# A change to a kernel

A Trainium2 kernel in raw Bass. Each change is traced through the code before it is run; then its result is given, and at the end why.

## The inputs

From the reference program:

~~~python
kernel_name = 'mk_gnn_resnorm_d1_gnn_r8_823984'
_drawn_inputs = setup_inputs
def setup_inputs(seed: int=0):
    np.random.seed(seed)
    _w = jnp.asarray
    def _rec_inputs():
        import jax
        import jax.numpy as jnp
        _gk = jax.random.key(seed)
        x = -0.000202 + 1 * jax.random.normal(jax.random.fold_in(_gk, 1), (6250, 128), jnp.float32)
        src = jax.random.randint(jax.random.fold_in(_gk, 2), (100000,), 0, 6250, jnp.int32)
        dst = jax.random.randint(jax.random.fold_in(_gk, 3), (100000,), 0, 6250, jnp.int32)
        _o = jnp.argsort(dst, stable=True)
        src = src[_o]
        dst = dst[_o]
        edge_attr_128 = -8.16379e-05 + 0.999858 * jax.random.normal(jax.random.fold_in(_gk, 12), (100000, 128), jnp.float32)
        return (x, src, dst, edge_attr_128)
    x, src, dst, edge_attr_128 = _rec_inputs()
    def _L0_gnn_setup():
        import jax, jax.numpy as jnp
        import numpy as np
        N_NODES = 6250
        N_EDGES = 100000
        D = 128
        RRELU_SLOPE = (1.0 / 8.0 + 1.0 / 3.0) / 2.0
        def _layer(h, edge_feats, src, dst, deg, iso, Wn, Ws, Wi, num_nodes):
            msg = (h[src] + edge_feats) @ Wn.T
            agg = jax.ops.segment_sum(msg, dst, num_segments=num_nodes)
            agg = agg / jnp.maximum(deg, 1.0)[:, None]
            self_msg = jnp.where(iso[:, None], h @ Wi.T, h @ Ws.T)
            x = agg + self_msg
            return jnp.where(x >= 0, x, RRELU_SLOPE * x)
        key = jax.random.key(seed)
        ks = jax.random.split(key, 10)
        s = 1.0 / np.sqrt(D)
        return {'node_feats': jax.random.normal(ks[0], (N_NODES, D), dtype=jnp.float32), 'edge_feats': jax.random.normal(ks[1], (N_EDGES, D), dtype=jnp.float32), 'src': jax.random.randint(ks[2], (N_EDGES,), 0, N_NODES, dtype=jnp.int32), 'dst': jax.random.randint(ks[3], (N_EDGES,), 0, N_NODES, dtype=jnp.int32), 'Wn0': jax.random.uniform(ks[4], (D, D), jnp.float32, -s, s), 'Ws0': jax.random.uniform(ks[5], (D, D), jnp.float32, -s, s), 'Wi0': jax.random.uniform(ks[6], (D, D), jnp.float32, -s, s), 'Wn1': jax.random.uniform(ks[7], (D, D), jnp.float32, -s, s), 'Ws1': jax.random.uniform(ks[8], (D, D), jnp.float32, -s, s), 'Wi1': jax.random.uniform(ks[9], (D, D), jnp.float32, -s, s)}
    _L0_gnn_all = _L0_gnn_setup()
    _L0_gnn_in = {k: v for k, v in _L0_gnn_all.items() if k in ('Wn0', 'Ws0', 'Wi0', 'Wn1', 'Ws1', 'Wi1')}
    del _L0_gnn_all
    return {'x': x, 'src': src, 'dst': dst, 'edge_attr_128': edge_attr_128, 'L0_gnn_Wn0': _L0_gnn_in['Wn0'], 'L0_gnn_Ws0': _L0_gnn_in['Ws0'], 'L0_gnn_Wi0': _L0_gnn_in['Wi0'], 'L0_gnn_Wn1': _L0_gnn_in['Wn1'], 'L0_gnn_Ws1': _L0_gnn_in['Ws1'], 'L0_gnn_Wi1': _L0_gnn_in['Wi1']}
def setup_inputs(seed=0):
    import zlib
    import numpy as np
    out = dict(_drawn_inputs(seed))
    spreads = {}
    factors = {}
    for name, (base, spread) in spreads.items():
        noise = np.random.default_rng([zlib.crc32(name.encode()), seed]).standard_normal(out[name].shape)
        drawn = base * np.exp(spread * noise) if base else spread * noise
        out[name] = jnp.asarray(drawn.astype(out[name].dtype))
    for name, factor in factors.items():
        out[name] = (out[name] * factor).astype(out[name].dtype)
    return out
~~~

## The kernel

This version passes the check below. Parts that the changes do not touch are left out, as marked.

~~~python
import concourse.bass as bass
from concourse import mybir
from contextlib import ExitStack
def gnn_resnorm_kernel(nc, x_rows, x_cols, src, dst, edges, wn0, ws0, wi0, wn1, ws1, wi1, out):
    f32, i32, i16 = mybir.dt.float32, mybir.dt.int32, mybir.dt.int16
    bf16, f16 = mybir.dt.bfloat16, mybir.dt.float16
    ALU, ACT, AX = mybir.AluOpType, mybir.ActivationFunctionType, mybir.AxisListType
    EPS = 1e-5
    SLOPE = (1.0 / 8.0 + 1.0 / 3.0) / 2.0
    P = 128
    D = x_rows.shape[1]
    N = out.shape[0]
    SRC_TILES = -(-N // P)
    COLS = x_rows.shape[0]
    TRIO = 3 * P
    TRIOS = COLS // TRIO
    CHUNKS = src.shape[1]
    SUB = 4
    SLOTS = 4
    GC = SUB * SLOTS
    GROUPS = CHUNKS // GC
    STEPS = GROUPS // 3
    SC = 3 * GC
    W = 64
    PAIRS = GC // 2
    WP = 24
    CODES = SRC_TILES * WP
    BANKS = 3
    PIECE = CODES // BANKS
# ... lines 30 to 37 left out
    assert COLS == TRIOS * TRIO and PIECE <= 512 and CHUNKS % GENERAL == 0
    ORDER = [("gather", SUB * j, j) for j in range(SLOTS)]
    for j in range(SLOTS):
        ORDER += [("count", GC + SUB * j, j), ("gather", 2 * GC + SUB * j, j)]
    SW = len(ORDER)
    LAST = ORDER[:SLOTS]
    ALL_WINDOWS = GROUPS * SLOTS
    GATHERED = (2 * STEPS + 1) * SLOTS
    x_parts_rows = nc.dram_tensor("x_parts_rows", (COLS, PARTS * D), bf16, kind="Internal").ap()
    h_parts_rows = nc.dram_tensor("h_parts_rows", (COLS, PARTS * D), bf16, kind="Internal").ap()
    h_cols = nc.dram_tensor("h_cols", (P, COLS), f32, kind="Internal").ap()
    ctx = ExitStack()
    with ctx:
        def sb(name, shape, dt=f32):
            return ctx.enter_context(nc.sbuf_tensor(name, shape, dt))
        def sem(name):
            return ctx.enter_context(nc.semaphore(name))
        EDGE, ROW, DEG = range(3)
        sums = sb("sums", [P, 3, COLS])
        x_stage = sums[:, DEG, 0:SRC_TILES * D].rearrange("p (t d) -> p t d", d=D)
        h_parts = sb("h_parts", [P, SRC_TILES, PARTS, D], bf16)
        counts = sb("counts", [P, PAIRS, CODES], bf16)
        tables = counts[:, :, :].rearrange("p a b -> p (a b)").bitcast(f32)
        TABLES = tables.shape[1] // CHUNKS
        dst_f, dst_raw, scratch_a, scratch_b, first_dst, src_raw = (
            tables[:, i * CHUNKS:(i + 1) * CHUNKS] for i in range(TABLES))
# ... lines 64 to 70 stand in the diff
        pair_i = sb("pair_i", [1, STEPS, PAIRS], i32)
        bad = sb("bad", [P, 1])
        general = sb("general", [1, 1], i32)
        ones = sb("ones", [P, P])
        ones_b = sb("ones_b", [P, P], bf16)
        zeros = sb("zeros", [P, TRIO], bf16)
        column = sb("column", [P, P], bf16)
        codes = sb("codes", [P, CODES], f16)
        ident = sb("ident", [P, P])
        idx = sb("idx", [P, GC], i32)
        rows = sb("rows", [P, GC, PARTS * D], bf16)
        feats = sb("feats", [P, RING * SUB, D])
        feats_rest = sb("feats_rest", [P, RING * SUB, D])
        feats_last = sb("feats_last", [P, RING * SUB, D], bf16)
# ... lines 85 to 97 stand in the diff
        row_parts = sb("row_parts", [P, 3, PARTS, D], bf16)
        turned = sb("turned", [P, TRIO])
        x_trio = turned
# ... lines 101 to 105 left out
        def bank(name, n=1):
            return ctx.enter_context(nc.psum_tensor(name, [P, n, 512], f32))
        ps_win = [bank(f"ps_win{i}") for i in range(2)]
# ... lines 109 to 115 stand in the diff
        iotas_made = sem("iotas_made")
        setup_step = sem("setup_step")
        bases_spread = sem("bases_spread")
        pairs_spread = sem("pairs_spread")
        bad_counted = sem("bad_counted")
        setup_done = sem("setup_done")
# ... lines 122 to 128 left out
        onehot_ready = {kind: sem(f"onehot_{kind}_ready") for kind in ("gather", "count")}
        rows_gathered = [sem(f"rows_gathered{j}") for j in range(SLOTS)]
        feats_loaded = [sem(f"feats_loaded{j}") for j in range(RING)]
        rest_made = sem("rest_made")
# ... lines 133 to 139 stand in the diff
        pair_added = sem("pair_added")
        pool_step = sem("pool_step")
        dve_step = sem("dve_step")
        pe_step = sem("pe_step")
        act_step = sem("act_step")
        rel_ready = sem("rel_ready")
# ... lines 146 to 159 stand in the diff
        last_part_made = sem("last_part_made")
        parts_stored = sem("parts_stored")
        h_turned = sem("h_turned")
        turned_kept = sem("turned_kept")
# ... lines 164 to 178 left out
        def at(v, n=1):
            return bass.ds(v, n)
        def zero(v):
            return isinstance(v, int) and v == 0
# ... lines 183 to 186 left out
        def windows_before(layer, s, general_path=False):
# ... lines 188 to 193 left out
        def _(sp):
# ... lines 195 to 198 left out
            sp.wait_ge(setup_step, 1)
            for r in (0, P + SRC_TILES * P):
                sp.dma_start(x_parts_rows[r:r + P, :], zeros[:, :]).then_inc(x_parts_stored, 16)
            sp.dma_start(src_raw.bitcast(i32), src[:, :]).then_inc(src_loaded, 16)
            for k, w in enumerate((wn0, ws0, wi0, wn1, ws1, wi1)):
                sp.dma_start(wts[:, k, :], w[:, :]).then_inc(wts_loaded, 16)
# ... lines 205 to 212 left out
            def load_feats(chunk, slot, n=SUB):
                sp.dma_start(feats[:, SUB * slot:SUB * slot + n, :],
                             edges[:, at(chunk, n), :]).then_inc(feats_loaded[slot], 16)
            def load_h(layer, u):
# ... lines 217 to 219 left out
                sp.dma_start(h_in[:, :], (x_cols, h_cols)[layer][:, at(u * TRIO, TRIO)]).then_inc(h_loaded, 16)
            def load_x(u):
                if not zero(u):
                    sp.wait_ge(res_made, u)
                sp.dma_start(x_trio[:, :].rearrange("p (t d) -> p t d", d=D),
                             by_tile(x_rows[at(u * TRIO, TRIO), :])).then_inc(x_loaded, 16)
            def step(s):
                for k in range(SW):
                    sp.wait_ge(window_summed, s * SW + k + 1)
# ... lines 229 to 232 left out
            sp.wait_ge(setup_done, 1)
            flag = load_flag(mybir.EngineType.SP)
            with sp.If(flag == 0):
# ... lines 236 to 240 left out
                sp.wait_ge(window_summed, STEPS * SW + 1)
                load_feats(STEPS * SC + LAST[3][1], 3 % RING)
                load_h(0, STEPS)
                sp.wait_ge(parts_stored, 16 * TRIOS)
                sp.wait_ge(turned_stored, 16 * TRIOS)
                sp.wait_ge(group_multiplied, STEPS)
# ... lines 247 to 250 left out
            with sp.Else():
                with sp.Fori(0, ROUNDS) as r:
                    sp.wait_ge(window_summed, r * TRIED + 1)
# ... lines 254 to 258 left out
                sp.wait_ge(turned_stored, 16 * TRIOS)
# ... lines 260 to 265 left out
        def _(pool):
# ... lines 267 to 274 left out
            def gather(table, n, j):
                pool.wait_ge(idx_ready, n + 1)
                pool.sem_inc(pool_step, 1)
# ... lines 278 to 281 left out
            def layers(windows, slots):
                for layer, table in enumerate((x_parts_rows, h_parts_rows)):
                    if layer == 0:
                        pool.wait_ge(x_parts_stored, 16 * (CUTS + 2))
                    else:
                        pool.wait_ge(parts_stored, 16 * TRIOS)
                    pool.sem_inc(pool_step, 1)
# ... lines 289 to 291 left out
            pool.wait_ge(setup_done, 1)
# ... lines 293 to 298 left out
        def _(dve):
            def setup(ins):
                ins.then_inc(setup_step, 1)
                done[0] += 1
                return done[0]
# ... lines 304 to 312 left out
            dve.wait_ge(setup_step, n_dst)
# ... lines 314 to 317 left out
            n_bases = setup(nc.vector.tensor_scalar(pair_f[0:1, :, :], first, float(COLS - P - WP), None, ALU.min))
            dve.wait_ge(setup_step, n_bases)
            setup(nc.vector.tensor_scalar(base_i[0:1, :], base_f[0:1, :], float(P), None, ALU.add))
            setup(nc.vector.tensor_scalar(pair_i[0:1, :, :], pair_f[0:1, :, :], float(P), None, ALU.add))
# ... lines 322 to 333 left out
            nc.vector.memset(sums[:, DEG, :], 0.0).then_inc(degrees_cleared, 1)
            dve.wait_ge(iotas_made, 4)
            setup(nc.vector.tensor_single_scalar(ident[:, :], agg[:, 0:P], 0.0, ALU.is_equal))
            dve.wait_ge(bases_spread, 1)
            dst_w = dst_f.rearrange("p (s c) -> p s c", c=SUB)
            rel_f = scratch_a.rearrange("p (s c) -> p s c", c=SUB)
            setup(nc.vector.tensor_tensor(rel_f, dst_w,
                                          ps_node[:, 0, 0:ALL_WINDOWS].unsqueeze(2).to_broadcast([P, ALL_WINDOWS, SUB]),
                                          ALU.subtract))
# ... lines 343 to 348 stand in the diff
            setup(nc.vector.tensor_tensor(scratch_b, dst_f, first_dst, ALU.is_lt))
            dve.wait_ge(setup_step, n + 1)
            setup(nc.vector.tensor_tensor(first_dst, dst_raw, scratch_b, ALU.max))
            dve.wait_ge(pairs_spread, 1)
            def of_counted(t):
                return t[:, 0:STEPS * SC].rearrange("p (s c) -> p s c", c=SC)[:, :, GC:2 * GC]
# ... lines 355 to 361 stand in the diff
            n = setup(nc.vector.tensor_tensor(rel_p.rearrange("p (q c) -> p q c", c=2),
                                              rel_p.rearrange("p (q c) -> p q c", c=2), pair_base, ALU.subtract))
            dve.wait_ge(setup_step, n)
            out_p = scratch_b[:, 0:STEPS * GC]
            n = setup(nc.vector.tensor_single_scalar(out_p, rel_p, float(WP), ALU.is_ge))
            dve.wait_ge(setup_step, n)
            n = setup(nc.vector.scalar_tensor_tensor(out_p, rel_p, 0.0, out_p, ALU.is_lt, ALU.max))
            dve.wait_ge(setup_step, n)
            n = setup(nc.vector.tensor_tensor(first_dst[:, 0:STEPS * GC], first_dst[:, 0:STEPS * GC], out_p, ALU.max))
            dve.wait_ge(setup_step, n)
            n_bad = setup(nc.vector.reduce_max(bad[:, :], first_dst, AX.X))
            dve.wait_ge(src_loaded, 16)
            src_i = src_raw.bitcast(i32)
            setup(nc.vector.tensor_scalar(src_idx[:, :], src_i, float(P), None, ALU.add))
            part_i = dst_raw.bitcast(i32)
            n = setup(nc.vector.tensor_single_scalar(part_i, src_i, 7, ALU.logical_shift_right))
            dve.wait_ge(setup_step, n)
            n = setup(nc.vector.tensor_copy(scratch_b, part_i))
            dve.wait_ge(setup_step, n)
            setup(nc.vector.tensor_single_scalar(part_i, src_i, P - 1, ALU.bitwise_and))
# ... lines 382 to 391 stand in the diff
            dve.wait_ge(bad_counted, 1)
            nc.vector.tensor_scalar(general[0:1, 0:1], ps_node[0:1, 0, 256:257], 1.0, None, ALU.min).then_inc(setup_done, 1)
            def place_indices(chunk, j):
                nc.vector.tensor_copy(idx[:, SUB * j:SUB * (j + 1)], src_idx[:, at(chunk, SUB)]).then_inc(idx_ready, 1)
            def make_onehot(kind, chunk, j):
                nc.vector.tensor_tensor(onehot[kind][:, SUB * j:SUB * (j + 1), :],
# ... lines 398 to 412 stand in the diff
                nc.vector.tensor_tensor(feats_rest[:, c, :], feats[:, c, :], upper(feats[:, c, :]),
                                        ALU.subtract).then_inc(rest_made, 1)
# ... lines 415 to 417 left out
            def add_window(layer, kind, col, ps):
                if layer:
                    what = slice(ROW, ROW + 1)
                elif kind == "gather":
                    what = slice(EDGE, DEG + 1)
                else:
                    what = slice(EDGE, DEG + 1, 2)
                s = sums[:, what, at(col, W)]
                p = ps[:, 0, 0:3 * W].rearrange("p (k w) -> p k w", w=W)[:, what, :]
                return nc.vector.tensor_tensor(s, s, p, ALU.add)
            def node_inputs(layer, u):
                n = layer * TRIOS + u
                trio = at(u * TRIO, TRIO)
                deg = sums[:, DEG, trio]
                if not zero(n):
                    dve.wait_ge(node_out, n)
# ... lines 434 to 468 stand in the diff
                    dve.wait_ge(last_part_made, u)
                nc.vector.tensor_tensor(h_rest[:, :], h_row[:, :], upper(h_row[:, :]),
                                        ALU.subtract).then_inc(h_rest_made, 1)
                dve.wait_ge(h_rest_made, u + 1)
                if not zero(u):
                    dve.wait_ge(parts_stored, 16 * u)
                nc.vector.tensor_tensor(row_parts[:, :, 2, :], h_rest[:, :].rearrange("p (t d) -> p t d", d=D),
                                        upper(h_rest[:, :]).rearrange("p (t d) -> p t d", d=D),
                                        ALU.subtract).then_inc(last_part_made, 1)
            def statistics(u):
                dve.wait_ge(h_made, TRIOS + u + 1)
                dve.wait_ge(x_loaded, 16 * (u + 1))
                if zero(u):
                    dve.wait_ge(last_part_made, TRIOS)
                else:
                    dve.wait_ge(out_stored, 16 * u)
                nc.vector.tensor_tensor(res[:, :], h_row[:, :], x_trio[:, :], ALU.add).then_inc(res_made, 1)
                dve.wait_ge(res_made, u + 1)
                for t in range(3):
                    nc.vector.bn_stats(stats[:, t, :], res[:, t * D:(t + 1) * D]).then_inc(stats_made, 1)
                dve.wait_ge(stats_made, 3 * (u + 1))
                dve.sem_inc(dve_step, 1)
                for t in range(3):
                    nc.vector.bn_aggr(mv[:, t, :], stats[:, t, :]).then_inc(mv_made, 1)
            def normalize(u):
                dve.wait_ge(std_made, u + 1)
                nc.vector.reciprocal(rstd[:, :], std[:, :]).then_inc(rstd_made, 1)
                dve.wait_ge(rstd_made, u + 1)
                dve.wait_ge(mv_made, 3 * (u + 1))
                for t in range(3):
                    r = res[:, t * D:(t + 1) * D]
                    nc.vector.tensor_scalar(r, r, mv[:, t, 0:1], rstd[:, t:t + 1],
                                            ALU.subtract, ALU.mult).then_inc(y_made, 1)
            def load_columns(table, first, n, most):
                return nc.values_load_multi_w_load_instructions(
                    table[0:1, at(first, n)], (mybir.EngineType.DVE,), min_val=P, max_val=most,
                    skip_runtime_bounds_check_because="the setup keeps the bases within the columns")[1]
            pair_base_of = pair_i[0:1, :, :].rearrange("o s q -> o (s q)")
            def step(layer, s, u=None, last=False):
                if u is not None:
# ... lines 509 to 512 left out
                    dve.wait_ge(pair_added, (layer * STEPS + s) * PAIRS)
                    node_inputs(layer, u)
                ws = order(layer, None if last else s)
                bases = load_columns(base_i, s * 3 * SLOTS, SLOTS if last else 3 * SLOTS, COLS - W)
                before = windows_before(layer, s)
                for k, (kind, chunk, j) in enumerate(ws):
                    n = before + k
                    dve.wait_ge(window_summed, n + 1)
                    if not zero(n):
# ... lines 522 to 528 stand in the diff
                            make_onehot(kind, chunk, j)
                    else:
                        ahead = s * SC + chunk + 2 * GC if chunk < GC else (s + 1) * SC + chunk - 2 * GC
                        place_indices(ahead, j)
                        make_onehot(kind, ahead, j)
                    if layer == 0 and not (last and k >= len(ws) - RING + 1):
                        uses, slot = divmod(k + RING - 1, RING)
                        cut_feats(n + RING - 1, slot, s * (SW // RING) + uses)
# ... lines 537 to 543 stand in the diff
                            cut_h(u)
                        else:
                            statistics(u)
                    if u is not None and k == 1 and layer:
                        normalize(u)
                if not last:
                    g = layer * STEPS + s
                    cols = load_columns(pair_base_of, s * PAIRS, PAIRS, COLS - WP)
                    dve.wait_ge(group_multiplied, g + 1)
                    dve.wait_ge(window_added, before + len(ws))
                    for q in range(PAIRS):
                        r = sums[:, ROW, at(cols[q], WP)]
                        if not (zero(g) and q == 0):
                            dve.wait_ge(pair_added, g * PAIRS + q)
                        nc.vector.tensor_tensor(r, r, ps_dense[:, 0, q * WP:(q + 1) * WP],
                                                ALU.add).then_inc(pair_added, 1)
# ... lines 560 to 567 left out
            def tried_round(layer, r):
                before = (layer * ROUNDS + r) * TRIED
                dve.wait_ge(window_summed, before + 1)
                dve.wait_ge(rel_ready, before + layer * ROUNDS + r + 1)
                nc.vector.tensor_copy(idx[:, 0:GENERAL], src_idx[:, at(r * GENERAL, GENERAL)]).then_inc(idx_ready, 2)
                nc.vector.tensor_scalar(rel_w[:, :], dst_f[:, at(r * GENERAL, GENERAL)], float(P), None,
                                        ALU.add).then_inc(rel_ready, 1)
# ... lines 575 to 577 left out
                with dve.Fori(0, TRIED) as w:
                    n = before + w
                    dve.wait_ge(window_summed, n + 1)
                    dve.wait_ge(rel_ready, n + layer * ROUNDS + r + 2)
                    for k in range(GENERAL):
                        last = nc.vector.tensor_scalar(onehot["gather"][:, k, :], column[:, 0:W], rel_w[:, k:k + 1],
                                                       None, ALU.is_equal)
                    last.then_inc(onehot_ready["gather"], 1)
                    dve.wait_ge(onehot_ready["gather"], n + 1)
                    nc.vector.tensor_scalar(rel_w[:, :], rel_w[:, :], float(W), None,
                                            ALU.subtract).then_inc(rel_ready, 1)
                    dve.wait_ge(window_summed, n + 2)
                    add_window(layer, "gather", w * W, ps_win[0]).then_inc(window_added, 1)
            dve.wait_ge(setup_done, 1)
            flag = load_flag(mybir.EngineType.DVE)
            with dve.If(flag == 0):
# ... lines 594 to 604 stand in the diff
                    step(layer, 0)
                    with dve.Fori(1, STEPS) as s:
                        step(layer, s, u=s - 1)
                    step(layer, STEPS, u=STEPS - 1, last=True)
                    dve.wait_ge(window_added, ALL_WINDOWS + layer * GATHERED)
                    node_trio(layer, TRIOS - 1)
                    if layer == 0:
                        dve.wait_ge(sums_cleared, TRIOS)
            with dve.Else():
                dve.sem_inc(window_summed, 1)
                dve.sem_inc(window_added, 1)
                dve.sem_inc(rel_ready, 1)
                for layer in range(2):
# ... lines 618 to 621 left out
                    with dve.Fori(1, TRIOS) as u:
                        node_trio(layer, u)
                    if layer == 0:
                        dve.wait_ge(sums_cleared, TRIOS)
        @block.scalar
        def _(act):
            for i in range(CUTS):
                t = slice(CUT * i, CUT * (i + 1))
                act.wait_ge(x_staged[i], 16)
                nc.scalar.copy(h_parts[:, t, 0, :], upper(x_stage[:, t, :])).then_inc(x_part[0], 1)
                act.wait_ge(x_rest, i + 1)
                nc.scalar.copy(h_parts[:, t, 1, :], upper(x_stage[:, t, :])).then_inc(x_part[1], 1)
            def keep_counts(layer, s, q):
                g = layer * STEPS + s
                for b in range(BANKS):
                    act.wait_ge(piece_counted, (g * PAIRS + q) * BANKS + b + 1)
                    if q == 0 and b == 0 and not zero(g):
# ... lines 639 to 650 stand in the diff
                    act.wait_ge(parts_stored, 16 * u)
                nc.scalar.copy(row_parts[:, :, 0, :],
                               upper(h_row[:, :]).rearrange("p (t d) -> p t d", d=D)).then_inc(part_copied, 1)
                act.wait_ge(h_rest_made, u + 1)
                nc.scalar.copy(row_parts[:, :, 1, :],
                               upper(h_rest[:, :]).rearrange("p (t d) -> p t d", d=D)).then_inc(part_copied, 1)
                act.wait_ge(part_copied, 2 * (u + 1))
                act.wait_ge(last_part_made, u + 1)
                act.dma_start(by_tile(h_parts_rows[at(u * TRIO, TRIO), :]),
                              row_parts[:, :, :, :].rearrange("p t k d -> p t (k d)")).then_inc(parts_stored, 16)
            def keep_turned(u):
# ... lines 662 to 668 stand in the diff
                act.wait_ge(mv_made, 3 * (u + 1))
                nc.scalar.activation(std[:, :], mv[:, :, 1], ACT.Sqrt, bias=eps[:, :]).then_inc(std_made, 1)
            def store(u, first=0, full=3, tail=0):
                act.wait_ge(y_made, 3 * (u + 1))
                act.dma_start(by_tile(out[at(u * TRIO - P + first * P, (full - first) * P), :]),
                              res[:, first * D:full * D].rearrange("p (t d) -> p t d", d=D)).then_inc(out_stored, 16)
                if tail:
                    act.dma_start(out[N - tail:N, :], res[0:tail, full * D:(full + 1) * D]).then_inc(out_stored, 16)
            def store_any(u):
                if zero(u):
                    store(u, first=1)
                elif isinstance(u, int) and u == TRIOS - 1:
                    store(u, full=1, tail=N % P)
# ... lines 682 to 693 stand in the diff
                        else:
                            root(u)
                    if q == 5:
                        if layer == 0:
# ... lines 698 to 705 stand in the diff
                else:
                    root(u)
                    store_any(u)
# ... lines 709 to 714 stand in the diff
                    with act.Fori(2, STEPS) as s:
                        step(layer, s, s - 1)
                    node_trio(layer, STEPS - 1)
                    node_trio(layer, TRIOS - 1)
            with act.Else():
                for layer in range(2):
                    node_trio(layer, 0)
                    with act.Fori(1, TRIOS - 1) as u:
                        node_trio(layer, u)
                    node_trio(layer, TRIOS - 1)
            act.wait_ge(out_stored, 16 * (TRIOS + 1))
        @block.tensor
        def _(pe):
# ... lines 728 to 734 stand in the diff
            nc.tensor.matmul(ps_node[0:1, 0, 256:257], bad[:, :], ones[:, 0:1],
                             start=True, stop=True).then_inc(bad_counted, 1)
            def sum_window(layer, kind, ps, slot, feats_slot, n=SUB):
                r0, f0 = SUB * slot, SUB * feats_slot
                parts = {
                    EDGE: lambda k: [upper(feats[:, f0 + k, :]), upper(feats_rest[:, f0 + k, :]), feats_last[:, f0 + k, :]],
                    ROW: lambda k: [rows[:, r0 + k, i * D:(i + 1) * D] for i in range(PARTS)],
                    DEG: lambda k: [ones_b[:, :]],
                }
                for what, cut in parts.items():
                    if (layer and what != ROW) or (kind == "count" and what == ROW):
                        continue
                    lefts = [(left, k) for k in range(n) for left in cut(k)]
                    for i, (left, k) in enumerate(lefts):
                        last = nc.tensor.matmul(ps[:, 0, what * W:(what + 1) * W], left, onehot[kind][:, r0 + k, :],
                                                start=(i == 0), stop=(i == len(lefts) - 1))
# ... lines 751 to 757 stand in the diff
                    for c in range(2):
                        last = nc.tensor.matmul(ps_count[:, b, 0:PIECE], is_lane[:, q % 2, c, :],
                                                is_code[:, q % 2, c, b * PIECE:(b + 1) * PIECE],
                                                start=(c == 0), stop=(c == 1))
                    last.then_inc(piece_counted, 1)
            def multiply(layer, s, i):
                g = layer * STEPS + s
                if i == 0:
# ... lines 766 to 771 stand in the diff
                    for k in range(PARTS):
                        last = nc.tensor.matmul(ps_dense[:, 0, 0:PAIRS * WP], h_parts[:, t, k, :],
                                                counts[:, :, t * WP:(t + 1) * WP],
                                                start=(t == 0 and k == 0), stop=(t == SRC_TILES - 1 and k == PARTS - 1))
                if i == CUTS - 1:
# ... lines 777 to 798 stand in the diff
                pieces = list(range(CUTS))
                for k, (kind, chunk, j) in enumerate(order(layer, None if last else s)):
                    n = before + k
                    nth = 2 * SLOTS * s + j + (0 if chunk < GC else SLOTS)
                    if kind == "gather":
                        pe.wait_ge(onehot_ready[kind], layer * GATHERED + nth + 1)
                        uses = layer * GATHERED // SLOTS + 2 * s + (0 if chunk < GC else 1)
                        pe.wait_ge(rows_gathered[j], 16 * SUB * (uses + 1))
                    else:
                        pe.wait_ge(onehot_ready[kind], s * SLOTS + j + 1)
                    if layer == 0:
                        pe.wait_ge(feats_cut, n + 1)
                    if not (isinstance(n, int) and n < 2):
                        pe.wait_ge(window_added, n - 1)
                    sum_window(layer, kind, ps_win[k % 2], j, k % RING).then_inc(window_summed, 1)
                    if last:
# ... lines 815 to 819 left out
                    if chunk < GC:
                        count_pair(layer, s, 2 * k)
                        count_pair(layer, s, 2 * k + 1)
                        if k == 0 and u is not None:
# ... lines 824 to 829 left out
            def tried_round(layer, r):
                for j in range(2):
                    if layer == 0:
                        pe.wait_ge(feats_cut, r * 2 + j + 1)
                    pe.wait_ge(rows_gathered[j], 16 * SUB * (layer * ROUNDS + r + 1))
                pe.sem_inc(pe_step, 1)
                with pe.Fori(0, TRIED) as w:
                    n = (layer * ROUNDS + r) * TRIED + w
                    pe.wait_ge(onehot_ready["gather"], n + 1)
                    pe.wait_ge(window_added, n + 1)
                    sum_window(layer, "gather", ps_win[0], 0, 0, n=GENERAL).then_inc(window_summed, 1)
            pe.wait_ge(setup_done, 1)
# ... lines 842 to 871 left out
    P, GROUP = 128, 2048
    n, e = x.shape[0], src.shape[0]
    before, after, e_pad = P, -(n + P) % (3 * P), -e % GROUP
# ... lines 875 to 882 left out
    for layer in range(2):
        for kind in "nsi":
# ... lines 885 to 895 left out
~~~

## The check

Each version is built for the chip and then run in the instruction-level simulator with its race detector on. The run must end, and the outputs must be finite and agree with the reference within bounds. A version can fail by a data race, a semaphore race, a deadlock, NaN or inf, wrong values, a read of memory that it has not written, or a refusal by the build. The simulator fills memory that was never written with NaN and refuses most reads of bytes that still belong to an earlier tile.

## Change 1, to the kernel above

~~~diff
--- before.py
+++ after.py
@@ -64,7 +64,8 @@
         src_idx = sb("src_idx", [P, CHUNKS], i16)
         rel = sb("rel", [P, (STEPS + 1) * SC], bf16)
         code = sb("code", [P, STEPS + 1, GC])
-        lane_of = sb("lane_of", [P, STEPS + 1, GC])
+        less_lane = sb("less_lane", [P, STEPS + 1, GC])
+        less_rel = sb("less_rel", [P, STEPS + 1, GC])
         base_f = sb("base_f", [1, ALL_WINDOWS])
         base_i = sb("base_i", [1, ALL_WINDOWS], i32)
         pair_f = sb("pair_f", [1, STEPS, PAIRS])
@@ -85,13 +86,18 @@
         onehot = {kind: sb(f"onehot_{kind}", [P, GC, W], bf16) for kind in ("gather", "count")}
         is_code = sb("is_code", [P, 2, 2, CODES], bf16)
         is_lane = sb("is_lane", [P, 2, 2, P], bf16)
+        lane_squares = sb("lane_squares", [P, 2 * P], bf16)
+        rel_squares = sb("rel_squares", [P, SUB * W], bf16)
         rel_w = sb("rel_w", [P, GENERAL])
         wts = sb("wts", [P, 6, D])
         agg = sb("agg", [P, TRIO])
-        degree = sb("degree", [P, TRIO])
+        deg_row = sb("deg_row", [1, TRIO])
+        deg_inv = sb("deg_inv", [P, TRIOS, 3])
+        inv_now = sb("inv_now", [P, 3])
         h_in = sb("h_in", [P, TRIO])
         h_con = sb("h_con", [P, TRIO])
-        leaked = sb("leaked", [P, TRIO])
+        mean = sb("mean", [P, TRIO])
+        total = sb("total", [P, TRIO])
         h_row = sb("h_row", [P, TRIO])
         h_rest = sb("h_rest", [P, TRIO])
         res = h_rest
@@ -109,7 +115,7 @@
         ps_count = bank("ps_count", BANKS)
         ps_dense = bank("ps_dense")
         ps_node = bank("ps_node")
-        ps_turn = bank("ps_turn")
+        ps_self = bank("ps_self")
         dst_loaded = sem("dst_loaded")
         src_loaded = sem("src_loaded")
         wts_loaded = sem("wts_loaded")
@@ -133,7 +139,10 @@
         feats_cut = sem("feats_cut")
         window_summed = sem("window_summed")
         window_added = sem("window_added")
-        pair_ready = sem("pair_ready")
+        codes_ready = sem("codes_ready")
+        lanes_squared = sem("lanes_squared")
+        lanes_ready = sem("lanes_ready")
+        rel_squared = sem("rel_squared")
         piece_counted = sem("piece_counted")
         piece_kept = sem("piece_kept")
         group_multiplied = sem("group_multiplied")
@@ -146,14 +155,16 @@
         h_loaded = sem("h_loaded")
         agg_summed = sem("agg_summed")
         con_made = sem("con_made")
+        deg_taken = sem("deg_taken")
+        deg_turned = sem("deg_turned")
         deg_clamped = sem("deg_clamped")
         deg_inverted = sem("deg_inverted")
-        factor_made = sem("factor_made")
+        mean_made = sem("mean_made")
+        total_made = sem("total_made")
         h_split = sem("h_split")
         node_in = sem("node_in")
         sums_cleared = sem("sums_cleared")
         node_out = sem("node_out")
-        leak_made = sem("leak_made")
         h_made = sem("h_made")
         part_copied = sem("part_copied")
         h_rest_made = sem("h_rest_made")
@@ -343,6 +354,11 @@
             n = setup(nc.vector.tensor_single_scalar(scratch_b, dst_f, float(N), ALU.is_lt))
             dve.wait_ge(setup_step, n)
             setup(nc.vector.tensor_copy(rel[:, 0:CHUNKS], scratch_a))
+            n = setup(nc.vector.tensor_scalar(less_rel[:, 0:STEPS, :],
+                                              scratch_a[:, 0:STEPS * SC].rearrange("p (s c) -> p s c", c=SC)[:, :, GC:2 * GC],
+                                              -1.0, None, ALU.mult))
+            dve.wait_ge(setup_step, n)
+            setup(nc.vector.tensor_copy(less_rel[:, STEPS, :], less_rel[:, 0, :]))
             n = setup(nc.vector.scalar_tensor_tensor(dst_raw, scratch_a, float(W), scratch_b, ALU.is_ge, ALU.mult))
             dve.wait_ge(setup_step, n)
             n = setup(nc.vector.scalar_tensor_tensor(dst_raw, scratch_a, 0.0, dst_raw, ALU.is_lt, ALU.max))
@@ -355,7 +371,7 @@
             def pairs(t):
                 return t.rearrange("p s (q c) -> p s q c", c=2)
             PW = STEPS * PAIRS
-            pair_base = ps_turn[:, 0, 0:PW].unsqueeze(2).to_broadcast([P, PW, 2])
+            pair_base = ps_self[:, 0, 0:PW].unsqueeze(2).to_broadcast([P, PW, 2])
             rel_p = scratch_a[:, 0:STEPS * GC]
             n = setup(nc.vector.tensor_copy(rel_p.rearrange("p (s c) -> p s c", c=GC), of_counted(dst_f)))
             dve.wait_ge(setup_step, n)
@@ -382,10 +398,10 @@
             n = setup(nc.vector.scalar_tensor_tensor(code[:, 0:STEPS, :], of_counted(scratch_b), float(WP),
                                                      rel_p.rearrange("p (s c) -> p s c", c=GC), ALU.mult, ALU.add))
             dve.wait_ge(setup_step, n)
-            n = setup(nc.vector.tensor_copy(lane_of[:, 0:STEPS, :], of_counted(part_i)))
+            n = setup(nc.vector.tensor_scalar(less_lane[:, 0:STEPS, :], of_counted(part_i), -1.0, None, ALU.mult))
             dve.wait_ge(setup_step, n)
             setup(nc.vector.tensor_copy(code[:, STEPS, :], code[:, 0, :]))
-            n = setup(nc.vector.tensor_copy(lane_of[:, STEPS, :], lane_of[:, 0, :]))
+            n = setup(nc.vector.tensor_copy(less_lane[:, STEPS, :], less_lane[:, 0, :]))
             dve.wait_ge(setup_step, n)
             setup_marks["bases"], setup_marks["bad"] = n_bases, n_bad
             dve.wait_ge(degrees_cleared, 1)
@@ -398,15 +414,13 @@
                                         column[:, 0:W].unsqueeze(1).to_broadcast([P, SUB, W]),
                                         rel[:, at(chunk, SUB)].unsqueeze(2).to_broadcast([P, SUB, W]),
                                         ALU.is_equal).then_inc(onehot_ready[kind], 1)
-            def make_pair(n, s, q):
+            def make_codes(n, s, q):
                 if not (isinstance(n, int) and n < 2):
                     dve.wait_ge(piece_counted, (n - 1) * BANKS)
                 for c in range(2):
-                    nc.vector.tensor_scalar(is_code[:, q % 2, c, :], codes[:, :], code[:, at(s), 2 * q + c],
-                                            None, ALU.is_equal)
-                    last = nc.vector.tensor_scalar(is_lane[:, q % 2, c, :], column[:, :], lane_of[:, at(s), 2 * q + c],
+                    last = nc.vector.tensor_scalar(is_code[:, q % 2, c, :], codes[:, :], code[:, at(s), 2 * q + c],
                                                    None, ALU.is_equal)
-                last.then_inc(pair_ready, 1)
+                last.then_inc(codes_ready, 1)
             def cut_feats(n, slot, uses):
                 c = slice(SUB * slot, SUB * (slot + 1))
                 dve.wait_ge(feats_loaded[slot], 16 * (uses + 1))
@@ -434,35 +448,40 @@
                 nc.vector.tensor_tensor(agg[:, :], sums[:, EDGE, trio], sums[:, ROW, trio],
                                         ALU.add).then_inc(agg_summed, 1)
                 nc.vector.tensor_single_scalar(h_con[:, :], deg, 0.0, ALU.is_gt).then_inc(con_made, 1)
-                if layer == 0:
-                    nc.vector.tensor_scalar_max(degree[:, :], deg, 1.0).then_inc(deg_clamped, 1)
-                    dve.wait_ge(deg_clamped, n + 1)
-                    nc.vector.reciprocal(degree[:, :], degree[:, :]).then_inc(deg_inverted, 1)
-                    dve.wait_ge(deg_inverted, n + 1)
-                    dve.wait_ge(con_made, n + 1)
-                    nc.vector.tensor_tensor(deg, degree[:, :], h_con[:, :], ALU.mult).then_inc(factor_made, 1)
                 dve.wait_ge(con_made, n + 1)
                 dve.wait_ge(h_loaded, 16 * (n + 1))
                 nc.vector.tensor_tensor(h_con[:, :], h_in[:, :], h_con[:, :], ALU.mult).then_inc(h_split, 1)
-                dve.wait_ge(agg_summed, n + 1)
-                if layer == 0:
-                    dve.wait_ge(factor_made, n + 1)
-                nc.vector.tensor_tensor(agg[:, :], agg[:, :], deg, ALU.mult).then_inc(node_in, 1)
                 dve.wait_ge(h_split, n + 1)
                 nc.vector.tensor_tensor(h_in[:, :], h_in[:, :], h_con[:, :], ALU.subtract).then_inc(node_in, 1)
-                if layer == 0:
-                    nc.vector.tensor_tensor(sums[:, ROW, trio], zeros[:, :], zeros[:, :],
-                                            ALU.add).then_inc(sums_cleared, 1)
+            def invert(layer, u):
+                n = layer * TRIOS + u
+                if not zero(n):
+                    dve.wait_ge(mean_made, 3 * n)
+                if layer:
+                    nc.vector.tensor_copy(inv_now[:, :], deg_inv[:, at(u), :]).then_inc(deg_inverted, 1)
+                    return
+                dve.wait_ge(deg_turned, u + 1)
+                nc.vector.tensor_scalar_max(inv_now[:, :], ps_dense[:, 0, PAIRS * WP:PAIRS * WP + 3], 1.0).then_inc(deg_clamped, 1)
+                dve.wait_ge(deg_clamped, u + 1)
+                nc.vector.reciprocal(inv_now[:, :], inv_now[:, :]).then_inc(deg_inverted, 1)
+                dve.wait_ge(deg_inverted, u + 1)
+                nc.vector.tensor_tensor(deg_inv[:, at(u), :], inv_now[:, :], zeros[:, 0:3], ALU.add)
             def activate(layer, u):
                 n = layer * TRIOS + u
+                invert(layer, u)
+                if not zero(n):
+                    dve.wait_ge(h_made, n)
+                dve.wait_ge(mean_made, 3 * (n + 1))
+                nc.vector.tensor_tensor(total[:, :], ps_self[:, 0, 0:TRIO], mean[:, :], ALU.add).then_inc(total_made, 1)
                 if layer == 0 and not zero(u):
                     dve.wait_ge(part_copied, 2 * u)
                     dve.wait_ge(h_turned, u)
                 elif layer and zero(u):
                     dve.wait_ge(part_copied, 2 * TRIOS)
                     dve.wait_ge(h_turned, TRIOS)
-                dve.wait_ge(leak_made, n + 1)
-                nc.vector.tensor_tensor(h_row[:, :], ps_node[:, 0, 0:TRIO], leaked[:, :], ALU.max).then_inc(h_made, 1)
+                dve.wait_ge(total_made, n + 1)
+                nc.vector.scalar_tensor_tensor(h_row[:, :], total[:, :], SLOPE, total[:, :],
+                                               ALU.mult, ALU.max).then_inc(h_made, 1)
             def cut_h(u):
                 dve.wait_ge(h_made, u + 1)
                 if not zero(u):
@@ -522,7 +541,7 @@
                         dve.wait_ge(window_added, n)
                     add_window(layer, kind, bases[chunk // SUB], ps_win[k % 2]).then_inc(window_added, 1)
                     if kind == "count":
-                        make_onehot(kind, (s + 1) * SC + chunk, j)
+                        pass
                     elif last:
                         if layer == 0:
                             place_indices(chunk, j)
@@ -537,7 +556,7 @@
                     if chunk < GC and not last:
                         for q in (2 * k + 2, 2 * k + 3):
                             m = (layer * STEPS + s) * PAIRS + q
-                            make_pair(m, s + q // PAIRS, q % PAIRS)
+                            make_codes(m, s + q // PAIRS, q % PAIRS)
                     if u is not None and k == 0:
                         activate(layer, u)
                         if layer == 0:
@@ -594,11 +613,8 @@
                 for kind, chunk, j in LAST:
                     place_indices(chunk, j)
                     make_onehot(kind, chunk, j)
-                for kind, chunk, j in ORDER:
-                    if kind == "count":
-                        make_onehot(kind, chunk, j)
                 for q in range(2):
-                    make_pair(q, 0, q)
+                    make_codes(q, 0, q)
                 for k in range(RING - 1):
                     cut_feats(k, k, 0)
                 for layer in range(2):
@@ -639,12 +655,46 @@
                         act.wait_ge(group_multiplied, g)
                     nc.scalar.copy(counts[:, q, b * PIECE:(b + 1) * PIECE],
                                    ps_count[:, b, 0:PIECE]).then_inc(piece_kept, 1)
-            def leak(layer, u):
+            def make_lanes(n, s, q):
+                if not zero(n):
+                    act.wait_ge(lanes_ready, n)
+                act.wait_ge(setup_done, 1)
+                act.sem_inc(act_step, 1)
+                for c in range(2):
+                    nc.scalar.activation(lane_squares[:, c * P:(c + 1) * P], column[:, :], ACT.Square,
+                                         bias=less_lane[:, at(s), 2 * q + c]).then_inc(lanes_squared, 1)
+                act.wait_ge(lanes_squared, 2 * (n + 1))
+                nc.scalar.activation(is_lane[:, q % 2, :, :].rearrange("p c l -> p (c l)"), lane_squares[:, :], ACT.Relu,
+                                     bias=ones[:, 0:1], scale=-2.0).then_inc(lanes_ready, 1)
+            def make_onehot(n, s, j):
+                if not (isinstance(n, int) and n < SLOTS):
+                    act.wait_ge(window_summed, (s - 1) * SW + SLOTS + 2 * j + 1)
+                if not zero(n):
+                    act.wait_ge(onehot_ready["count"], n)
+                act.sem_inc(act_step, 1)
+                for c in range(SUB):
+                    nc.scalar.activation(rel_squares[:, c * W:(c + 1) * W], column[:, 0:W], ACT.Square,
+                                         bias=less_rel[:, at(s), SUB * j + c]).then_inc(rel_squared, 1)
+                act.wait_ge(rel_squared, SUB * (n + 1))
+                nc.scalar.activation(onehot["count"][:, SUB * j:SUB * (j + 1), :].rearrange("p c w -> p (c w)"),
+                                     rel_squares[:, :], ACT.Relu, bias=ones[:, 0:1], scale=-2.0
+                                     ).then_inc(onehot_ready["count"], 1)
+            def take_degree(u):
+                if not zero(u):
+                    act.wait_ge(deg_turned, u)
+                act.wait_ge(agg_summed, u + 1)
+                act.sem_inc(act_step, 1)
+                nc.scalar.copy(deg_row[0:1, :], sums[0:1, DEG, at(u * TRIO, TRIO)]).then_inc(deg_taken, 1)
+                nc.scalar.copy(sums[:, ROW, at(u * TRIO, TRIO)], zeros[:, :]).then_inc(sums_cleared, 1)
+            def scale(layer, u):
                 n = layer * TRIOS + u
                 act.wait_ge(node_out, n + 1)
+                act.wait_ge(deg_inverted, n + 1)
                 if not zero(n):
-                    act.wait_ge(h_made, n)
-                nc.scalar.mul(leaked[:, :], ps_node[:, 0, 0:TRIO], SLOPE).then_inc(leak_made, 1)
+                    act.wait_ge(total_made, n)
+                for t in range(3):
+                    nc.scalar.activation(mean[:, t * D:(t + 1) * D], ps_node[:, 0, t * D:(t + 1) * D], ACT.Copy,
+                                         scale=inv_now[:, t:t + 1]).then_inc(mean_made, 1)
             def keep_h(u):
                 act.wait_ge(h_made, u + 1)
                 if not zero(u):
@@ -662,7 +712,7 @@
                 act.wait_ge(h_turned, u + 1)
                 if not zero(u):
                     act.wait_ge(turned_stored, 16 * u)
-                nc.scalar.copy(turned[:, :], ps_turn[:, 0, 0:TRIO]).then_inc(turned_kept, 1)
+                nc.scalar.copy(turned[:, :], ps_node[:, 0, 0:TRIO]).then_inc(turned_kept, 1)
                 act.wait_ge(turned_kept, u + 1)
                 act.dma_start(h_cols[:, at(u * TRIO, TRIO)], turned[:, :]).then_inc(turned_stored, 16)
             def root(u):
@@ -682,12 +732,15 @@
                 else:
                     store(u)
             def step(layer, s, u=None):
+                if u is not None and layer == 0:
+                    take_degree(u)
                 for q in range(PAIRS):
                     keep_counts(layer, s, q)
+                    make_lanes((layer * STEPS + s) * PAIRS + q + 2, s + (q + 2) // PAIRS, (q + 2) % PAIRS)
                     if u is None:
                         continue
                     if q == 1:
-                        leak(layer, u)
+                        scale(layer, u)
                     if q == 3:
                         if layer == 0:
                             keep_h(u)
@@ -698,8 +751,13 @@
                             keep_turned(u)
                         else:
                             store_any(u)
+                if layer == 0:
+                    for j in range(SLOTS):
+                        make_onehot((s + 1) * SLOTS + j, s + 1, j)
             def node_trio(layer, u):
-                leak(layer, u)
+                if layer == 0:
+                    take_degree(u)
+                scale(layer, u)
                 if layer == 0:
                     keep_h(u)
                     keep_turned(u)
@@ -709,6 +767,10 @@
             act.wait_ge(setup_done, 1)
             flag = load_flag(mybir.EngineType.Activation)
             with act.If(flag == 0):
+                for q in range(2):
+                    make_lanes(q, 0, q)
+                for j in range(SLOTS):
+                    make_onehot(j, 0, j)
                 for layer in range(2):
                     step(layer, 0)
                     step(layer, 1, 0)
@@ -728,7 +790,7 @@
             pe.wait_ge(setup_step, setup_marks["bases"])
             nc.tensor.matmul(ps_node[:, 0, 0:ALL_WINDOWS], ones[0:1, :], base_f[0:1, :],
                              start=True, stop=True).then_inc(bases_spread, 1)
-            nc.tensor.matmul(ps_turn[:, 0, 0:STEPS * PAIRS], ones[0:1, :],
+            nc.tensor.matmul(ps_self[:, 0, 0:STEPS * PAIRS], ones[0:1, :],
                              pair_f[0:1, :, :].rearrange("o s q -> o (s q)"),
                              start=True, stop=True).then_inc(pairs_spread, 1)
             pe.wait_ge(setup_step, setup_marks["bad"])
@@ -751,7 +813,8 @@
                 return last
             def count_pair(layer, s, q):
                 n = (layer * STEPS + s) * PAIRS + q
-                pe.wait_ge(pair_ready, n + 1)
+                pe.wait_ge(codes_ready, n + 1)
+                pe.wait_ge(lanes_ready, n + 1)
                 for b in range(BANKS):
                     if not zero(n):
                         pe.wait_ge(piece_kept, (n - 1) * BANKS + b + 1)
@@ -766,6 +829,10 @@
                     pe.wait_ge(piece_kept, (g + 1) * PAIRS * BANKS)
                     if not zero(g):
                         pe.wait_ge(pair_added, g * PAIRS)
+                    if layer == 0 and not zero(s):
+                        pe.wait_ge(deg_clamped, s)
+                    elif layer and zero(s):
+                        pe.wait_ge(deg_clamped, TRIOS)
                     if layer:
                         pe.wait_ge(parts_loaded, 16 * CUTS)
                 for t in range(CUT * i, CUT * (i + 1)):
@@ -777,22 +844,30 @@
                     last.then_inc(group_multiplied, 1)
             def node_products(layer, u):
                 n = layer * TRIOS + u
-                pe.wait_ge(node_in, 2 * (n + 1))
                 if zero(n):
                     pe.wait_ge(wts_loaded, 16 * 6)
                 else:
                     pe.wait_ge(h_made, n)
+                    pe.wait_ge(turned_kept, u if layer == 0 else TRIOS)
+                if layer == 0:
+                    pe.wait_ge(deg_taken, u + 1)
+                    for t in range(3):
+                        last = nc.tensor.matmul(ps_dense[:, 0, PAIRS * WP + t:PAIRS * WP + t + 1], deg_row[0:1, t * P:(t + 1) * P],
+                                                ones[0:1, 0:1], start=True, stop=True)
+                    last.then_inc(deg_turned, 1)
+                pe.wait_ge(node_in, n + 1)
                 for t in range(3):
-                    for k, left in enumerate((agg, h_con, h_in)):
-                        last = nc.tensor.matmul(ps_node[:, 0, t * D:(t + 1) * D], left[:, t * P:(t + 1) * P],
-                                                wts[:, 3 * layer + k, :], start=(k == 0), stop=(k == 2))
+                    for k, left in ((0, agg), (1, h_con), (2, h_in)):
+                        last = nc.tensor.matmul((ps_self if k else ps_node)[:, 0, t * D:(t + 1) * D],
+                                                left[:, t * P:(t + 1) * P], wts[:, 3 * layer + k, :],
+                                                start=(k != 2), stop=(k != 1))
                 last.then_inc(node_out, 1)
             def turn(u):
                 pe.wait_ge(h_made, u + 1)
                 if not zero(u):
                     pe.wait_ge(turned_kept, u)
                 for t in range(3):
-                    last = nc.tensor.transpose(ps_turn[:, 0, t * P:(t + 1) * P], h_row[:, t * D:(t + 1) * D], ident[:, :])
+                    last = nc.tensor.transpose(ps_node[:, 0, t * P:(t + 1) * P], h_row[:, t * D:(t + 1) * D], ident[:, :])
                 last.then_inc(h_turned, 1)
             def step(layer, s, u=None, last=False):
                 before = windows_before(layer, s)
~~~

### Trace

1. Hunks in order.
   - Setup buffers: `lane_of` becomes `less_lane`, and `less_rel` is added.
   - Scratch: `lane_squares`, `rel_squares`, `deg_row`, `deg_inv`, `inv_now`, `mean` and `total` come in; `degree` and `leaked` go.
   - PSUM: `ps_turn` becomes `ps_self`.
   - Semaphores: `pair_ready` splits into `codes_ready` and `lanes_ready`; degree, mean and total semaphores are added.
   - DVE setup writes the negated tables. `make_pair` shrinks to `make_codes`.
   - `node_inputs` loses the degree factor and the ROW clear; `invert` is new; `activate` adds `ps_self` and `mean`.
   - ACT gains `make_lanes`, `make_onehot`, `take_degree` and `scale`.
   - PE waits on the new semaphores, writes three degree columns in `ps_dense`, splits products over `ps_node` and `ps_self`, and turns into `ps_node`.

2. Space. N=6250 gives SRC_TILES 49; COLS 6528, TRIOS 17, CHUNKS 784, GROUPS 49, STEPS 16, PAIRS 8, CODES 1176. RING is not printed; the wait `STEPS * SW + 1` before loading into `3 % RING` fits 3.
   - sums 78336, h_parts 37632, counts 18816: 134784.
   - src_idx, rel, code, less_lane, less_rel: 6464, giving 141248. Bases and pairs 2592, plus two scalars: 143848.
   - ones, ones_b, zeros, column, codes, ident, idx: 4720, giving 148568. rows 12288: 160856. Three feats buffers 15360: 176216.
   - onehots 4096, is_code 9408, is_lane 1024, squares 1024: 191768. wts 3072, agg, deg_row and six trio buffers 12288, deg_inv and inv_now 216: 207344.
   - row_parts 2304, turned 1536: 211184. rel_w and the unprinted small statistics add a few hundred bytes.
   The Trainium skill's SBUF page gives about 208 KiB usable, 212992 bytes. The sum fits with over 1 KiB left at RING 3. RING 4 would not fit, but the old code would also have been at the edge.

3. Are the tables right? `less_rel` reads `scratch_a` after the wait on `n`, before `rel_p` overwrites it, and takes columns GC:2*GC, the count chunks. Row STEPS copies row 0. `less_lane` has the same form, int32 times -1 into f32. `setup_done` follows `dve.wait_ge(setup_step, n)`, and ACT waits for it, so all table bytes are written before ACT reads.

4. Values of the new one-hots. Square gives (column - lane)^2, then Relu(1 - 2*d^2): d=0 gives 1, |d|=1 gives -1 and so 0. Larger squares round in bf16 but stay far above 1/2. Correct.

5. `make_lanes` reuse. The slot is q%2. In a step, `keep_counts(layer, s, q)` waits for all three banks of pair g*8+q, then pair g*8+q+2 is written: the PE reads of that slot are finished. `lane_squares` reuse waits `lanes_ready, n`; the RAW waits `lanes_squared, 2*(n+1)`. The first trips n=0,1 use table row 0; the last is n=257 with s=16, inside STEPS+1 rows. Layer 0 ends with n=128,129 from row 16, a copy of row 0, which is what layer 1 needs.

6. `make_onehot` on ACT. ORDER puts count j at index 4+2j and SW=12. For s=1, j=0 the wait is window_summed 5, exactly the sum of step 0's count window 0. Middle s=8, j=3: 7*12+11=95, window 7*12+10. The PE wait `s * SLOTS + j + 1` matches n+1. Does it block? PE reaches index 10 of step s using one-hots made at the end of ACT's step s-1 and DVE adds only. No cycle there.

7. `make_codes`: `piece_counted, (n - 1) * BANKS` still covers pair n-2. Only the second write increments; DVE is strict FIFO by the skill's TensorE page, so its completion implies the first's. PE waits on both codes and lanes.

8. Does PE read `agg` with no wait on `agg_summed`? In layer 0 `deg_taken` follows ACT's `act.wait_ge(agg_summed, u + 1)`. In layer 1 only `node_in, n + 1` remains; it is a later instruction of the same FIFO engine, after the waited `con_made` and `h_split`, both issued after the add. The add is complete by then.

9. The ROW clear moves to ACT. `take_degree` waits `agg_summed`, so DVE's read is done. Can DVE adds of the same step touch trio s-1? Step s starts at edge 6144*s, near node 384*s, column 384*s+128; the trio ends at column 384*s. The random spread is around ten nodes, well inside 128. Layer 1 waits `sums_cleared, TRIOS`; ACT clears for u=0..14 in steps 1..15, then 15 and 16 in `node_trio`: 17.

10. `ps_dense` shared by degree columns 192..194 and the dense product. DVE finishes all pair additions (`pair_added` wait) before `agg_summed`, hence before `deg_taken` and PE's degree matmuls. The group of step s-1 is closed by then. Step s's multiply waits `deg_clamped, s`, which is u+1, so DVE has read. Layer 1's first multiply waits TRIOS. The start flags clear bits of the whole bank, but no group is open and the data stay. No bank conflict.

11. Degree values: deg_row [1,128] times ones [1,1] gives [128,1], node degree per partition. `deg_row` reuse waits `deg_turned, u`. The mean scaling after the matmul equals scaling before; isolated nodes have agg 0. DEG keeps raw degrees, so layer 1's `is_gt` still works.

12. `ps_node`: ACT's scale reads after `node_out`; PE's turn waits `h_made`, which follows `mean_made`; ACT copies after `h_turned`; the next products wait `turned_kept` u, or TRIOS in layer 1. `ps_self`: k=1 starts, k=2 accumulates; DVE reads it before `total_made`, `h_made` gates the next write. `total` reuse waits `h_made, n`; `mean` reuse waits `total_made, n`; `inv_now` waits `mean_made, 3*n`.

13. Cycle check, step s. ACT take_degree needs agg_summed, which needs step s-1's dense additions; ACT finished its keeps of s-1 already. PE: window 0, pairs 0 and 1 (lanes from the previous step), then node_products. DVE: codes 2,3 need pairs 0,1; then invert needs `deg_turned`. ACT's scale at q=1 needs those pairs and `deg_inverted`. DVE's total then needs `mean_made`. Each is supplied by an engine already past its blockers.

14. Operand shapes. `deg_inv[:, at(u), :]` is [P,1,3] beside `inv_now` [P,3] in an add and a copy. Element counts agree at 3 per partition; the Trainium skill does not say whether the builder insists on equal ranks. This stays a risk of refusal. `ACT.Copy` with a [P,1] scale and Square with a [P,1] bias are legal by the ScalarE page; DVE's `total` add has one PSUM input.

15. Weighing: no race, cycle or wrong value follows from the printed lines. The riskiest new access is the degree columns in `ps_dense`, closed by `pe.wait_ge(deg_clamped, s)`. The remaining doubts are the rank mismatch and the tight space. The forecast is a pass.

Verdict before the run: it passes the check (chance of passing: 74 in 100).

### Result

The version passed the check.

## Why change 1 passed

A near version failed with a data race:

~~~text
PsumBankConflict: PSUM bank conflict (core 0): DVE READ(ps_node) and the earlier PE WRITE(ps_node) both use PSUM bank 6, partitions 0-31, and nothing orders them: the earlier instruction is PE instruction #536 and engine DVE is only synchronized with PE instructions through #529.
Prior Instruction I-5371 :  PE Matmult out=[dt.float32@ps_node_set+256:[[512, 128], [1, 128]]] in=[dt.float32@wts_set:[[768, 128], [1, 128]], dt.float32@agg_set+256:[[384, 128], [1, 128]]] start_tensor_calc=True stop_tensor_calc=True tile_size=(128, 128) tile_position=(0, 0) 
[cut]
~~~

From that version to this one:

~~~diff
--- before.py
+++ after.py
@@ -462,5 +462,5 @@
                     return
                 dve.wait_ge(deg_turned, u + 1)
-                nc.vector.tensor_scalar_max(inv_now[:, :], ps_node[:, 0, TRIO:TRIO + 3], 1.0).then_inc(deg_clamped, 1)
+                nc.vector.tensor_scalar_max(inv_now[:, :], ps_dense[:, 0, PAIRS * WP:PAIRS * WP + 3], 1.0).then_inc(deg_clamped, 1)
                 dve.wait_ge(deg_clamped, u + 1)
                 nc.vector.reciprocal(inv_now[:, :], inv_now[:, :]).then_inc(deg_inverted, 1)
@@ -830,4 +830,8 @@
                     if not zero(g):
                         pe.wait_ge(pair_added, g * PAIRS)
+                    if layer == 0 and not zero(s):
+                        pe.wait_ge(deg_clamped, s)
+                    elif layer and zero(s):
+                        pe.wait_ge(deg_clamped, TRIOS)
                     if layer:
                         pe.wait_ge(parts_loaded, 16 * CUTS)
@@ -849,5 +853,5 @@
                     pe.wait_ge(deg_taken, u + 1)
                     for t in range(3):
-                        last = nc.tensor.matmul(ps_node[:, 0, TRIO + t:TRIO + t + 1], deg_row[0:1, t * P:(t + 1) * P],
+                        last = nc.tensor.matmul(ps_dense[:, 0, PAIRS * WP + t:PAIRS * WP + t + 1], deg_row[0:1, t * P:(t + 1) * P],
                                                 ones[0:1, 0:1], start=True, stop=True)
                     last.then_inc(deg_turned, 1)
~~~

The easiest place to break is the DVE read of the three degree columns. `deg_turned` only tells DVE that PE has written them. PE may then go on at once: in `node_products` it next waits for `node_in`, which does not depend on that read, and issues the nine products.

In the near version those columns stood in `ps_node`, the bank that the `agg` products write. The message names that pair: a DVE read of `ps_node` against a PE Matmult with `agg_set+256`, which is the `t` = 2, `k` = 0 product. PE #536 is the seventh instruction after #529, which fits that product following the last degree matmul (inferred from the code order).

The rule is on the PSUM skill page and in the message: two engines may not use one bank and quadrant unordered, even at disjoint columns. Here the columns go to `ps_dense[:, 0, PAIRS * WP:PAIRS * WP + 3]`, columns 192 to 194, and the products write only `ps_node` and `ps_self`. In every step before the last, PE's next writer of `ps_dense` is the dense product, and `pe.wait_ge(deg_clamped, s)` holds it until DVE has read. Between the last two trios the next writer is the next trio's degree matmul, which `pe.wait_ge(h_made, n)` holds. Layer 1's first product waits for `TRIOS`. On the other side, `pair_added` precedes `agg_summed`, which precedes `deg_taken`, so DVE's reads of the previous group end before PE writes the degrees.

On a chip. No chip run of this version is shown, and a pass in the simulator leaves that open.

The trace in hindsight. The forecast was right. Step 10 decided it: `pair_added` on one side and `deg_clamped` on the other keep PE's writes of `ps_dense` behind DVE's reads in the steps before the last, and step 15 named that line. One clause of step 6 is false: PE does not reach index 10 on the earlier one-hots and DVE adds only, because `count_pair` of the same step also waits for `lanes_ready` and `piece_kept` from ACT's same step. ACT gives both before the `make_onehot` calls at the end of its step, so the conclusion that there is no cycle holds. Recounted: 211184 bytes at RING 3, wait 95 for window index 10, last lane pair n=257 with row 16, 17 clears. Step 2 guessed RING, whose definition is left out, as are `GENERAL`, the width of `rel_w`, and the statistics buffers; the pass settles that the space suffices. It also settles step 14's doubt: the builder accepts the [P,1,3] operand beside [P,3]. Step 13 leans partly on left-out lines of the PE `step`, though `if k == 0 and u is not None:` is printed.

To carry over. When a small result is placed in spare columns of a PSUM bank, list every later read or write another engine makes in that bank and quadrant and find what holds it until the small result has been read; disjoint columns do not help.
